# A change to a kernel

A Trainium2 kernel in raw Bass. Each change is traced through the code before it is run; then its result is given, and at the end why.

## The inputs

From the reference program:

~~~python
kernel_name = 'mk_lm_tower_d1_tok_ids1024_r4_df337a'
~~~

The reference program's inputs, by name, type and shape:

~~~text
x: int32 [8, 512]
L0_tok_weight: float32 [8000, 256]
L0_attn_w_aq: float32 [256, 8, 128]
L0_attn_w_ak: float32 [256, 8, 128]
L0_attn_w_av: float32 [256, 8, 128]
L0_attn_w_ao: float32 [8, 128, 256]
L0_ffn_Wr: float32 [256, 8]
L0_ffn_W1: float32 [8, 256, 1024]
L0_ffn_b1: float32 [8, 1024]
L0_ffn_W2: float32 [8, 1024, 256]
L0_ffn_b2: float32 [8, 256]
~~~

## The kernel

This version passes the check below. Parts that the changes do not touch are left out, as marked.

~~~python
import concourse.bass as bass
from concourse import mybir
from concourse.alu_op_type import AluOpType as ALU
from contextlib import ExitStack
F32 = mybir.dt.float32
F32R = mybir.dt.float32r
BF16 = mybir.dt.bfloat16
I32 = mybir.dt.int32
ACT = mybir.ActivationFunctionType
AX = mybir.AxisListType
P = 128
B, T, M = 8, 512, 256
H, D = 8, 128
VOCAB = 8000
N = B * T
TB = T // P
KT = M // P
NB = N // P
E, DI, TOPK = 8, 1024, 1024
EPS = 1e-5
EARLY = 2
ROWS = [(3, 0, 0, 0), (2, 1, 0, 512), (1, 0, 0, 896), (0, 0, 256, 1152)]
P_COL = {ib: col for ib, _, _, col in ROWS}
ROW_AT = {ib: k for k, (ib, _, _, _) in enumerate(ROWS)}
# ... lines 25 to 29 left out
def build_attention(nc, a, ident, h2, x2, wr, early_lT, shared):
    ctx = ExitStack()
    with ctx:
# ... lines 33 to 36 left out
        w_qkv = {k: [sb(f"w{k}_{p}", [P, KT, H * D], F32R) for p in ("hi", "lo")] for k in "qkv"}
        w_o = [sb(f"wo_{p}", [P, H, M], F32R) for p in ("hi", "lo")]
        rope_t = sb("rope_t", [P, 2, T])
        mask_row = sb("mask_row", [P, T], BF16)
        neg_half = sb("neg_half", [P, TB])
        ids = sb("ids", [P, TB], I32)
        emb = sb("emb", [P, TB, M])
        emb_res = sb("emb_res", [P, TB, M])
        xn = h2
        stats = sb("stats", [P, TB, 6])
        mean_var = sb("mean_var", [P, TB, 2])
        rstd = sb("rstd", [P, TB])
# ... lines 49 to 52 left out
        xT = [sb(f"xT_{p}", [P, KT, T], F32R) for p in ("hi", "lo")]
        q_cos, q_sin = sb("q_cos", [P, T]), sb("q_sin", [P, T])
        k_cos, k_sin = sb("k_cos", [P, T]), sb("k_sin", [P, T])
        qT = [sb(f"qT_{p}", [P, 2, T], F32R) for p in ("hi", "lo")]
        kT_both = sb("kT_both", [P, 2, 2, T], F32R)
        kT = [kT_both[:, p] for p in range(2)]
        first_low = sb("first_low", [P, P])
        v = [sb(f"v_{p}", [P, 2 * TB, 4 * D], F32R) for p in ("hi", "lo")]
        prob = sb("prob", [P, 2, P_COLS])
        mask_f = prob[:, 0, 0:P]
# ... lines 63 to 65 left out
        pT = [sb(f"pT_{p}", [P, P_COLS], F32R) for p in ("hi", "lo")]
        oT = [sb(f"oT_{p}", [P, T], F32R) for p in ("hi", "lo")]
        bank = [ctx.enter_context(nc.psum_tensor(f"bank{i}", [P, 512], F32)) for i in range(8)]
        proj_ps, s_ps, r_ps = bank[0:2], bank[2:4], bank[6:8]
# ... lines 70 to 76 stand in the diff
            out_done r_evac
            early_tr early_copy0 early_copy1 early_logits
            shift_done shift2_done stats2_done aggr2_done var2_eps rstd2_done apart""".split()
        s = {n: sem(n) for n in names} | shared
        block = ctx.enter_context(nc.Block())
        def after(eng, name, count):
            if isinstance(count, int) and count <= 0:
                return
            eng.wait_ge(s[name], count)
# ... lines 86 to 91 left out
            body(B - 1, range(11), lambda h: h < H)
        wsrc = {k: a[f"w{k}"].rearrange("(t p) n -> p t n", p=P) for k in "qkv"}
        wraw = {k: x2[:, 8 * i:8 * i + 8, :].rearrange("p (t g) m -> p t (g m)", t=KT)
                for i, k in enumerate("qkv")}
# ... lines 96 to 111 stand in the diff
            def store_h2(b):
                after(sp, "r_evac", b + 1)
                sp.dma_start(out_b[:, bass.ds(b * TB, TB), :], h2[:]).then_inc(s["h2_out"], 16)
            def store_x2(b):
                after(sp, "x2_ready", TB * (b + 1))
                sp.dma_start(rows_b[:, bass.ds(b * TB, TB), 0:M], x2[:, bass.ds(b * TB, TB), :])\
                    .then_inc(s["x2_out"], 16)
            def body(b, slots, ok):
# ... lines 120 to 126 stand in the diff
                if not (isinstance(b, int) and b == 0):
                    store_x2(b - 1)
            batches(sp, body)
            store_h2(B - 1)
# ... lines 131 to 137 stand in the diff
                after(pool, "xn_ready", b)
                alone(pool)
# ... lines 140 to 146 stand in the diff
                nc.gpsimd.tensor_scalar(rstd[:], mean_var[:, :, 1], EPS, None, ALU.add)\
                    .then_inc(s["var_eps"], 1)
                after(pool, "var_eps", b + 1)
                nc.gpsimd.tensor_tensor(rstd[:], rstd[:], neg_half[:], ALU.pow)\
                    .then_inc(s["rstd_done"], 1)
# ... lines 152 to 159 left out
            def norm(b, h, ks):
                alone(pool)
                for k in ks:
                    ib, _, _, col = ROWS[k]
                    pr = prob[:, h % 2, col:col + (ib + 1) * P]
                    nc.gpsimd.tensor_scalar(pr, pr, row_inv[:, h % 2, k:k + 1], 1.0,
                                            ALU.mult, ALU.mult).then_inc(s["norm_done"], 1)
            def add(b, h, x):
                n = b * H + h
                if x == "q":
                    cos, sin = q_cos, q_sin
                    after(pool, "q_swap", n + 1)
                    nc.gpsimd.tensor_tensor(sin[:], sin[:], rope_t[:, 1, :], ALU.mult)\
                        .then_inc(s["q_sin"], 1)
                    after(pool, "q_sin", n + 1)
                else:
                    cos, sin = k_cos, k_sin
                    after(pool, "k_rope", n + 1)
                nc.gpsimd.tensor_tensor(cos[:], cos[:], sin[:], ALU.add).then_inc(s[f"{x}_add"], 1)
            def low(b, h, x):
                n = b * H + h
                cos, out = (q_cos, qT) if x == "q" else (k_cos, kT)
                after(pool, f"{x}_hi", n + 1)
                nc.gpsimd.tensor_tensor(out[1][:, h % 2, :], cos[:], out[0][:, h % 2, :].bitcast(F32),
                                        ALU.subtract).then_inc(s[f"{x}_lo"], 1)
# ... lines 185 to 190 stand in the diff
                    live = ok(h) and h < H
                    if live:
                        add(b, h, "q")
                    if ok(h - 2):
# ... lines 195 to 205 left out
                    if h == 3 and not (isinstance(b, int) and b == 0):
                        rsqrt2(b - 1)
                    if len(slots) == H and h == 5:
                        rsqrt(b + 1)
            batches(pool, body)
        @block.scalar
# ... lines 212 to 224 stand in the diff
                w = (ib + 1) * P
                after(act, "s_min", TB * n + k + 1)
                pr = prob[:, h % 2, col:col + w]
                nc.scalar.activation(pr, pr, ACT.Exp,
                                     bias=row_min[:, h % 2, k:k + 1], scale=-1.0,
                                     accum_out=row_sum[:, h % 2, k:k + 1]).then_inc(s["exp_done"], 1)
            def t_high(b, h, f):
# ... lines 232 to 236 left out
                hi_of(pT[0][:, col:col + w], t_ps[f][:, 0:w], "t_hi")
            def qk_high(b, h, x):
# ... lines 239 to 242 left out
                hi_of(out[0][:, h % 2, :], cos[:], f"{x}_hi")
            def swap(b, h):
# ... lines 245 to 247 left out
                nc.scalar.activation(q_sin[0:64, :], proj_ps[0][64:128, :], ACT.Copy)
                nc.scalar.activation(q_sin[64:128, :], proj_ps[0][0:64, :], ACT.Copy)\
                    .then_inc(s["q_swap"], 1)
            def early_copy(g):
                after(act, "early_tr", KT * g + 1)
                after(act, "q_lo" if g else "q_add", B * H)
                nc.scalar.activation(early_xT[g][0][:], proj_ps[0][:], ACT.Copy)\
# ... lines 255 to 259 left out
            def scaled(out, in_, rstd_of, shift_of, tb):
                return nc.scalar.activation(out, in_, ACT.Identity, bias=shift_of[:, tb:tb + 1],
                                            scale=rstd_of[:, tb:tb + 1])
            def normalise(b):
                after(act, "shift_done", b)
                after(act, "h2_out", 16 * (b - 1))
                after(act, "xt_tr", KT * b)
                for tb in range(TB):
                    last = scaled(xn[:, tb, :], emb[:, tb, :], rstd, shift, tb)
# ... lines 269 to 276 stand in the diff
            def v_high(b, h, i):
# ... lines 278 to 296 stand in the diff
                        normalise(b + 1)
                    if ok(h - 1):
                        exp(b, h - 1, 0)
                    if h == 9:
                        early_copy(1)
                    if ok(h - 3):
                        after(act, "o_done", n - 3 + 1)
                        after(act, "out_done", n - 3)
                        hi_of(oT[0][:], o_ps[:], "o_hi")
                    if ok(h - 2):
                        t_high(b, h - 2, 0)
                    if len(slots) == H and h == 7:
                        xt(b + 1)
# ... lines 310 to 314 left out
                    if isinstance(b, int) and b == 0 and h == 0:
                        act.wait_ge(s["wo_in"], 16)
                        hi_of(w_o[0][:], wraw_o, "w_hi")
# ... lines 318 to 329 left out
            batches(act, body)
        @block.vector
        def _(dve):
            def low_of(out, in_, hi, name):
# ... lines 334 to 340 stand in the diff
                after(dve, "stats_done", TB * (b + 1))
                alone(dve)
                for tb in range(TB):
                    last = nc.vector.bn_aggr(mean_var[:, tb, :], stats[:, tb, :])
                last.then_inc(s["aggr_done"], 1)
# ... lines 346 to 354 stand in the diff
                nc.vector.scalar_tensor_tensor(shift[:], mean_var[:, :, 0], -1.0, rstd[:],
                                               ALU.mult, ALU.mult).then_inc(s["shift_done"], 1)
# ... lines 357 to 363 stand in the diff
                after(dve, "q_lo", n)
                nc.vector.tensor_tensor(q_cos[:], proj_ps[0][:], rope_t[:, 0, :], ALU.mult)\
                    .then_inc(s["q_mul"], 1)
            def turn_k(b, h):
                n = b * H + h
                ps = proj_ps[1]
                after(dve, "k_proj", n + 1)
                after(dve, "k_lo", n)
                nc.vector.tensor_tensor(k_cos[:], ps[:], rope_t[:, 0, :], ALU.mult)
                nc.vector.tensor_tensor(k_sin[0:64, :], ps[64:128, :], rope_t[0:64, 1, :], ALU.mult)
                nc.vector.tensor_tensor(k_sin[64:128, :], ps[0:64, :], rope_t[64:128, 1, :], ALU.mult)\
                    .then_inc(s["k_rope"], 1)
            def t_low(b, h, f):
# ... lines 377 to 380 left out
                low_of(pT[1][:, col:col + w], t_ps[f][:, 0:w], pT[0][:, col:col + w], "t_lo")
            def minimum(b, h, k):
# ... lines 383 to 385 left out
                added = mask_row[:, T - w:T]
# ... lines 387 to 389 left out
                nc.vector.tensor_tensor_reduce(prob[:, h % 2, col:col + w], s_ps[bk][:, pc:pc + w],
                                               added, scale=-1.0 / D, scalar=3e38,
# ... lines 392 to 394 left out
            def first_row_low(b, h):
                _, bk, pc, _ = ROWS[3]
                nc.vector.tensor_tensor(first_low[:], s_ps[bk][:, pc + P:pc + 2 * P], mask_row[:, T - P:T],
                                        ALU.add).then_inc(s["s_first"], 1)
            def inverse(b, h, lo, hi):
                nc.vector.reciprocal(row_inv[:, h % 2, lo:hi], row_sum[:, h % 2, lo:hi])\
                    .then_inc(s["inv_done"], 1)
            def evacuate(b):
                after(dve, "out_done", H * (b + 1))
                after(dve, "res_in", 16 * (b + 1))
                after(dve, "xt_tr", KT * (b + 2) if not isinstance(b, int) or b < B - 1 else KT * B)
                for i in range(2):
                    last = nc.vector.tensor_tensor(
                        h2[:, 2 * i:2 * i + 2, :],
                        r_ps[i][:].rearrange("p (t m) -> p t m", m=M),
                        emb_res[:, 2 * i:2 * i + 2, :], ALU.add)
                last.then_inc(s["r_evac"], 1)
            def stats2_of(b, blocks):
                after(dve, "r_evac", b + 1)
                for tb in blocks:
                    last = nc.vector.bn_stats(stats2[:, tb, :], h2[:, tb, :])
                last.then_inc(s["stats2_done"], 1)
            def aggregate2(b):
                after(dve, "stats2_done", 2 * b + 2)
                alone(dve)
                for tb in range(TB):
                    last = nc.vector.bn_aggr(mean_var2[:, tb, :], stats2[:, tb, :])
                last.then_inc(s["aggr2_done"], 1)
            def shift2_of(b):
                after(dve, "rstd2_done", b + 1)
                after(dve, "x2_ready", TB * b)
                nc.vector.scalar_tensor_tensor(shift2[:], mean_var2[:, :, 0], -1.0, rstd2[:],
                                               ALU.mult, ALU.mult).then_inc(s["shift2_done"], 1)
            def layernorm2(b, h, half):
                if isinstance(b, int) and b == 0 or h >= H:
# ... lines 430 to 432 left out
            def side_work(b, h, more, half):
                blocks = range(2 * half, 2 * half + 2)
                layernorm2(b, h, half)
                if more and h == 5:
                    stats_of(b + 1, blocks)
                    if half:
                        aggregate(b + 1)
            def early_copy(g):
# ... lines 441 to 457 stand in the diff
                    live = ok(h) and h < H
                    if live:
                        rope_q(b, h)
# ... lines 461 to 471 left out
                    if h == 4 and not (isinstance(b, int) and b == 0):
# ... lines 473 to 478 left out
                    if ok(h - 3):
                        after(dve, "o_hi", n - 3 + 1)
                        low_of(oT[1][:], o_ps[:], oT[0][:], "o_lo")
                    if ok(h - 2):
                        t_low(b, h - 2, 0)
# ... lines 484 to 493 stand in the diff
                        after(dve, "s_done", 3 * (n - 1) + 3)
                        first_row_low(b, h - 1)
                        minimum(b, h - 1, 2)
# ... lines 497 to 508 left out
                    if h == 3 and not (isinstance(b, int) and b == 0):
# ... lines 510 to 514 left out
        def _(pe):
            PARTS = [(0, 0), (0, 1), (1, 0)]
            def products(out, pairs, start=True, stop=True):
                todo = [(l[i], r[j]) for l, r in pairs for i, j in PARTS]
                for c, (l, r) in enumerate(todo):
# ... lines 520 to 525 stand in the diff
                    after(pe, "k_rope" if kt else "q_swap", b * H)
                    for tb in range(TB):
                        last = nc.tensor.transpose(proj_ps[kt][:, tb * P:(tb + 1) * P],
                                                   xn[:, tb, kt * P:(kt + 1) * P], ident[:])
                    last.then_inc(s["xt_tr"], 1)
            def project(b, h, x):
                n = b * H + h
# ... lines 533 to 538 stand in the diff
                    after(pe, "v_lo", 2 * TB * b + 2)
                else:
                    after(pe, "k_rope", n)
                products(ps[:], [([w[:, kt, h * D:(h + 1) * D] for w in w_qkv[x]],
                                  [t[:, kt, :] for t in xT]) for kt in range(KT)])\
                    .then_inc(s[f"{x}_proj"], 1)
# ... lines 545 to 552 stand in the diff
                n = b * H + h
                for k in ks:
                    ib, bk, pc, _ = ROWS[k]
                    w = (ib + 1) * P
                    if ib == 0:
                        ql = [q[:, h % 2, 0:P] for q in qT]
                        nc.tensor.matmul(s_ps[bk][:, pc:pc + 2 * P], ql[0], kT_both[:, :, h % 2, 0:P],
                                         start=True, stop=False)
                        last = nc.tensor.matmul(s_ps[bk][:, pc:pc + P], ql[1], kT[0][:, h % 2, 0:P],
                                                start=False, stop=True)
                        continue
                    last = products(s_ps[bk][:, pc:pc + w],
# ... lines 565 to 567 left out
            def turn(b, h, f):
                n = b * H + h
                after(pe, "o_lo" if f == 1 else "t_lo", n if f == 1 else 3 * n + f // 2)
                for c, (jb, ib) in enumerate(T_FILLS[f][0]):
                    col = P_COL[ib] + jb * P
                    last = nc.tensor.transpose(t_ps[f][:, c * P:(c + 1) * P],
                                               prob[:, h % 2, col:col + P], ident[:])
                last.then_inc(s["t_done"], 1)
            def weigh(b, h):
# ... lines 577 to 579 left out
                after(pe, "v_lo", 2 * TB * b + TB * (g + 1) if 0 <= h < H
                      else 2 * TB * (b - 1) + TB * (g + 1))
                order = [0, 2, 3, 1]
                for jb in order:
                    if jb == order[-1]:
                        after(pe, "t_lo", 3 * n + 3)
                    w = T - jb * P
                    c = (h % 4) * D
                    last = products(o_ps[:, jb * P:T],
                                    [([x[:, g * TB + jb, c:c + D] for x in v],
                                      [x[:, PT_COL[jb]:PT_COL[jb] + w] for x in pT])],
                                    start=jb == 0, stop=jb == order[-1])
                last.then_inc(s["o_done"], 1)
            def output(b, h, half):
# ... lines 594 to 601 stand in the diff
                    last = products(r_ps[half][:, (ib % 2) * M:(ib % 2 + 1) * M],
                                    [([x[:, ib * P:(ib + 1) * P] for x in oT],
                                      [w[:, hh, :] for w in w_o])],
                                    start=hh == 0 and ib % 2 == 0,
# ... lines 606 to 608 left out
            def early_turn(g):
                after(pe, "x2_ready", TB * (g + 1))
                after(pe, "v_lo", 2 * TB * B)
                for kt in range(KT):
                    if g == 0:
                        after(pe, "k_rope" if kt else "q_swap", B * H)
                    else:
                        after(pe, f"early_copy{kt}", g)
                    for tb in range(TB):
                        last = nc.tensor.transpose(proj_ps[kt][:, tb * P:(tb + 1) * P],
                                                   x2[:, TB * g + tb, kt * P:(kt + 1) * P], ident[:])
                    last.then_inc(s["early_tr"], 1)
            def early_product(g):
                pe.wait_ge(s["wr_in"], 16)
                after(pe, "s_min", TB * B * H)
                for kt in range(KT):
                    after(pe, f"early_copy{kt}", g + 1)
# ... lines 626 to 643 stand in the diff
                        after(pe, "k_lo", n)
                        after(pe, "s_min", TB * (n - 1))
                        scores(b, h - 1, [0])
                        scores(b, h - 1, [1])
                    if h == 9:
                        early_turn(1)
                    if ok(h - 3):
                        weigh(b, h - 3)
                    if ok(h - 2):
# ... lines 653 to 659 stand in the diff
                    if len(slots) == H and h == 7:
                        xt(b + 1)
                    if ok(h - 1):
                        after(pe, "s_min", TB * (n - 1) + 1)
# ... lines 664 to 670 left out
                    if ok(h - 2):
                        after(pe, "norm_done", TB * (n - 2) + 4)
                        turn(b, h - 2, 1)
                    if ok(h - 3):
# ... lines 675 to 680 stand in the diff
HALF = 512
DT = DI // P
ROW = M + E
def build_middle(nc, a, ident, h2, x2, wr, early_lT, score, score_rows, shared):
    ctx = ExitStack()
    with ctx:
# ... lines 687 to 694 left out
        stats, mean_var = sb("r_stats", [P, TB, 6]), sb("r_mean_var", [P, TB, 2])
        rstd, neg_half = sb("r_rstd", [P, TB]), sb("r_neg_half", [P, TB])
# ... lines 697 to 745 left out
        raw1, raw2 = sb("raw1", [P, KT, DI]), sb("raw2", [P, DT, M])
        w1 = [[sb(f"w1_{i}{p}", [P, KT, DI], F32R) for p in ("hi", "lo")] for i in range(2)]
        w2 = [[sb(f"w2_{i}{p}", [P, DT, M], F32R) for p in ("hi", "lo")] for i in range(2)]
# ... lines 749 to 754 left out
        xT = [[sb(f"e_xT{i}{p}", [P, KT, TOPK], F32R) for p in ("hi", "lo")] for i in range(2)]
        hid = sb("hid", [P, 2, HALF])
        hT = [sb(f"hT_{p}", [P, 4, HALF], F32R) for p in ("hi", "lo")]
# ... lines 758 to 761 left out
        r_xT = [y[i][:].rearrange("p (k t) m -> p k (t m)", k=KT) for i in range(2)]
# ... lines 763 to 772 left out
        def after(eng, name, count):
            if isinstance(count, int) and count <= 0:
                return
            eng.wait_ge(s[name], count)
# ... lines 777 to 790 left out
        def hT_at(part, e, t):
            if e == E - 1 and t >= DT + RING:
                return xT[0][part][:].rearrange("p k (h n) -> p (k h) n", n=HALF)[:, t - DT - RING, :]
            return hT[part][:, t % RING, :]
        @block.sync
        def _(sp):
            def load(e):
                after(sp, "w_lo2", 2 * e)
                sp.dma_start(raw1[:], a["w1"][e].rearrange("(t p) n -> p t n", p=P))\
                    .then_inc(s["raw_in"], 16)
                sp.dma_start(raw2[:], a["w2"][e].rearrange("(t p) m -> p t m", p=P))\
                    .then_inc(s["raw_in"], 16)
            sp.dma_start(groups_f[:], a["groups"][:, :, :]).then_inc(s["c_in"], 16)
            sp.dma_start(b1_rows[:], a["b1"].rearrange("e (t p) -> (e t) p", p=P))\
                .then_inc(s["c_in"], 16)
            load(0)
            sp.wait_ge(s["x2_ready"], NB)
            sp.dma_start(a["rows"].rearrange("(b p) m -> p b m", p=P)[:, NB - TB:NB, 0:M],
                         x2[:, NB - TB:NB, :]).then_inc(s["x2_out"], 16)
            sp.wait_ge(s["r_score"], 2)
            sp.dma_start(a["rows"].rearrange("(b p) m -> p b m", p=P)[:, :, M:ROW],
                         score_rows[:]).then_inc(s["score_out"], 16)
            sp.wait_ge(s["r_tr"], 2 * (NG - EARLY))
            sp.wait_ge(s["x2_out"], 16 * B)
            sp.dma_start(b2, a["b2"].rearrange("(o e) m -> o e m", o=1).to_broadcast([P, E, M]))\
                .then_inc(s["b2_in"], 16)
            experts(sp, lambda e, i, more, more2: load(e + 1) if more else None)
            for half in range(2):
                sp.wait_ge(s[f"added{half}"], 16 * TB * E)
        @block.gpsimd
        def _(pool):
# ... lines 822 to 828 left out
            nc.gpsimd.tensor_scalar(rstd[:], mean_var[:, :, 1], EPS, None, ALU.add)\
                .then_inc(s["r_eps"], 1)
            pool.wait_ge(s["r_eps"], 1)
            nc.gpsimd.tensor_tensor(rstd[:], rstd[:], neg_half[:], ALU.pow)\
# ... lines 833 to 844 left out
            for r, delta in enumerate(DELTAS):
# ... lines 846 to 861 left out
            def add(e, i, half):
# ... lines 863 to 866 left out
                for c in range(TB):
                    nc.gpsimd.tensor_scalar(y[half][:, c, :], y[half][:, c, :],
                                            gate[i][:, TB * half + c:TB * half + c + 1], 1.0,
                                            ALU.mult, ALU.mult).then_inc(s["y_gated"], 1)
# ... lines 871 to 902 left out
        def _(dve):
# ... lines 904 to 914 left out
            def first_low(which, half):
                raw, w = ((raw1, w1), (raw2, w2))[which]
                n = (KT, DT)[which] // 2
                rows = slice(half * n, (half + 1) * n)
                dve.wait_ge(s["w_hi0"], 2 * which + half + 1)
                last = nc.vector.tensor_tensor(w[0][1][:, rows, :], raw[:, rows, :],
                                               w[0][0][:, rows, :].bitcast(F32), ALU.subtract)
                if half:
                    last.then_inc(s["w_lo2"], 1)
            for tb in range(TB):
                last = nc.vector.bn_stats(stats[:, tb, :], h2[:, tb, :])
            chained(last)
            for tb in range(TB):
                last = nc.vector.bn_aggr(mean_var[:, tb, :], stats[:, tb, :])
# ... lines 929 to 932 left out
            for tb in range(TB):
                nc.vector.tensor_scalar(x2[:, NB - TB + tb, :], h2[:, tb, :], mean_var[:, tb, 0:1],
                                        rstd[:, tb:tb + 1], ALU.subtract, ALU.mult)\
                    .then_inc(s["x2_ready"], 1)
            for g in range(EARLY + 2, NG):
                copy_half(g)
                if g == 4:
# ... lines 940 to 949 left out
                    nc.vector.tensor_scalar(groups[:, 2, :], expert_f[:], 0.5, None, ALU.mult)
                    nc.vector.tensor_tensor(groups[:, 1, :], expert_f[:], groups_f[:, 1, :], ALU.mult)\
# ... lines 952 to 963 left out
            nc.vector.tensor_tensor(logit[:], r_l_ps, top[:].unsqueeze(2).to_broadcast([P, NB, E]),
                                    ALU.subtract).then_inc(s["r_exp"], 1)
# ... lines 966 to 968 left out
            nc.vector.tensor_tensor(score[:].rearrange("p e b -> p b e"), logit[:],
                                    total_e[:].unsqueeze(2).to_broadcast([P, NB, E]), ALU.mult)\
                .then_inc(s["r_score"], 1)
            nc.vector.tensor_tensor(score_rows[:], logit[:],
                                    total_e[:].unsqueeze(2).to_broadcast([P, NB, E]), ALU.mult)\
# ... lines 974 to 1001 left out
            for r in range(ITERATIONS):
                counts(r)
                if r + 1 in (SWITCH, ITERATIONS):
# ... lines 1005 to 1007 left out
                    if r + 1 == SWITCH:
                        dve.wait_ge(s["key_parts"], 2)
                        search_step(nc.vector.tensor_scalar(chosen_hi[:], chosen_hi[:], 65536.0, None,
                                                            ALU.mult))
                        dve.wait_ge(s["s_step"], at[0])
                        search_step(nc.vector.scalar_tensor_tensor(key[:], key_hi[:], chosen_hi[:, 0:1],
                                                                   key_lo[:], ALU.subtract, ALU.add))
                        ready.append(at[0])
                else:
                    search_step(nc.vector.scalar_tensor_tensor(cand[:], move[:, r, :], steps[:, 0:1],
                                                               base3[:], ALU.mult, ALU.add))
# ... lines 1019 to 1026 left out
            def prefix(out, marks):
                return nc.vector.tensor_tensor_scan(out, all_ones[:], marks, 0.0, ALU.mult, ALU.add)
# ... lines 1029 to 1033 left out
            nc.vector.scalar_tensor_tensor(before_a, above, -4.0 * TOPK, before_a, ALU.mult, ALU.add)
            dve.wait_ge(s["ranked"], 1)
            chained(nc.vector.tensor_scalar(need[:], l_ps[:, 4:6], -1.0, float(TOPK),
                                            ALU.mult, ALU.add))
            nc.vector.scalar_tensor_tensor(chosen, before_e, need[:, 0:1], equal, ALU.is_le, ALU.mult)
            chained(nc.vector.tensor_scalar(before_e, before_e, need[:, 0:1], need[:, 1:2],
                                            ALU.min, ALU.subtract))
            chained(nc.vector.scalar_tensor_tensor(before_a, chosen, -4.0 * TOPK, before_a,
                                                   ALU.mult, ALU.add))
# ... lines 1043 to 1060 left out
            def one_hots(e):
# ... lines 1062 to 1069 left out
                if e > 0:
                    nc.vector.tensor_scalar(hot_b[:, :, 1, :], hot_b[:, :, 0, :], tok_no[:, 0:1], None,
                                            ALU.mult)
                nc.vector.tensor_tensor(hot_b[:, :, 2, :], hot_b[:, :, 0, :],
                                        blk_no[:].unsqueeze(2).to_broadcast([P, NB, LIST_A]),
                                        ALU.mult).then_inc(s["hot_ready"], 1)
            def write_list(e, i):
# ... lines 1077 to 1079 left out
                nc.vector.scalar_tensor_tensor(list_f[:], l_ps[0:LIST_A, LIST_A:2 * LIST_A], float(P),
                                               list_tok[:], ALU.mult, ALU.add)\
# ... lines 1082 to 1088 left out
            def low(out, in_, hi, name):
                nc.vector.tensor_tensor(out, in_, hi.bitcast(F32), ALU.subtract)\
# ... lines 1091 to 1095 left out
            def first_bias(e, i):
                after(dve, "b1_ready", e + 1)
                after(dve, "h_hi", STEPS * (e - 1))
                nc.vector.tensor_scalar(b1_e[i][:], b1[:, bass.ds(e * DT, DT)], 1.0, None, ALU.mult)\
                    .then_inc(s["b1_ready"], 1)
            def gates(e, i):
# ... lines 1102 to 1104 left out
                nc.vector.tensor_scalar(gate[i][:],
                                        got[i][:, :, bass.ds(e + M, 1)].rearrange("p c o -> p (c o)"),
                                        1.0, None, ALU.mult).then_inc(s["gate_ready"], 1)
            def xt_low(e, i, f):
# ... lines 1109 to 1112 left out
                low(xT[i][1][:, kt, cols], src[:], xT[i][0][:, kt, cols], "e_xt_lo")
# ... lines 1114 to 1133 left out
            def body(e, i, more, more2):
                for t in range(STEPS):
# ... lines 1136 to 1140 left out
                    if isinstance(e, int) and e == 0 and t in (3, 4):
                        xt_low(0, 0, t - 1)
                    if isinstance(e, int) and e == 0 and t == 4:
# ... lines 1144 to 1146 left out
                    if t == LAG and not (isinstance(e, int) and e == 0):
# ... lines 1148 to 1162 left out
            for c in range(TB):
# ... lines 1164 to 1167 left out
                nc.vector.tensor_scalar(y[1][:, c, :], y[1][:, c, :], gate[1][:, TB + c:TB + c + 1], None,
                                        ALU.mult).then_inc(s["last_gated"], 1)
        @block.scalar
        def _(act):
            def hi_of(out, in_, name):
                nc.scalar.activation(out, in_, ACT.Copy).then_inc(s[name], 1)
            def split_weights(e, i, which):
# ... lines 1175 to 1177 left out
                hi_of(w[i][0][:], raw[:], "w_hi2")
            def xt_high(e, i, f):
# ... lines 1180 to 1183 left out
                hi_of(xT[i][0][:, kt, g * HALF:(g + 1) * HALF], src[:], "e_xt_hi")
            def first_high(which, half):
                raw, w = ((raw1, w1), (raw2, w2))[which]
                n = (KT, DT)[which] // 2
                rows = slice(half * n, (half + 1) * n)
                act.wait_ge(s["raw_in"], 32)
                hi_of(w[0][0][:, rows, :], raw[:, rows, :], "w_hi0")
# ... lines 1191 to 1229 left out
            def body(e, i, more, more2):
                after(act, "b1_ready", e + 2)
                for t in range(STEPS):
# ... lines 1233 to 1235 left out
                    if isinstance(e, int) and e == 0 and t in (3, 4):
# ... lines 1237 to 1250 left out
        def _(pe):
            PARTS = [(0, 0), (0, 1), (1, 0)]
            def turn_score():
                for c in range(2):
                    last = nc.tensor.transpose(x_ps[:, c * P:(c + 1) * P],
                                               score[:].rearrange("p e (b c) -> p c (e b)", c=2)[:, c, :],
                                               ident[:])
# ... lines 1258 to 1262 left out
            for g in range(EARLY, NG + 2):
                if g < NG:
                    pe.wait_ge(s["x2_ready"], TB * (g + 1))
                    for kt in range(KT):
                        if g >= EARLY + 2:
                            pe.wait_ge(s[f"r_copy{kt}"], g - EARLY - 1)
                        for tb in range(TB):
                            last = nc.tensor.transpose(r_x_ps[g % 2][kt][:, tb * P:(tb + 1) * P],
                                                       x2[:, TB * g + tb, kt * P:(kt + 1) * P],
                                                       ident[:])
                        last.then_inc(s["r_tr"], 1)
                if EARLY < g <= NG:
# ... lines 1275 to 1277 left out
                    for kt in range(KT):
                        pe.wait_ge(s[f"r_copy{kt}"], u - EARLY + 1)
                        last = nc.tensor.matmul(r_lT_ps[u % 2], wr[:, kt, :], r_xT[u % 2][:, kt, :],
                                                start=kt == 0, stop=kt == KT - 1)
                    last.then_inc(s["r_logitsT"], 1)
                if g >= 2:
# ... lines 1284 to 1288 left out
                    for tb in range(TB):
                        src = early_lT[u] if u < EARLY else r_lT[u % 2]
                        last = nc.tensor.transpose(r_l_ps[:, TB * u + tb, :],
                                                   src[:, tb * P:(tb + 1) * P], ident[0:E, 0:E])
                    last.then_inc(s["r_logits_done"], 1)
                if g == 3:
                    pe.wait_ge(s["c_in"], 32)
                    nc.tensor.transpose(x_ps[:, 0:E * DT], b1_rows[:], ident[0:E * DT, 0:E * DT])\
# ... lines 1297 to 1309 left out
            for k, terms in enumerate([((0, 0), (1, 1)), ((1, 0), (1, 1))]):
                for n, (which, col) in enumerate(terms):
# ... lines 1312 to 1315 left out
            for c in range(2):
                last = nc.tensor.transpose(x_ps[:, c * P:(c + 1) * P], rank[:, c, :], ident[:])
# ... lines 1318 to 1337 left out
            def up(e, i, t):
# ... lines 1339 to 1341 left out
                todo = [(w1[i][x][:, kt, dt * P:(dt + 1) * P],
# ... lines 1343 to 1403 left out
def build(nc, a):
    ctx = ExitStack()
    with ctx:
# ... lines 1407 to 1411 left out
        ident = sb("ident", [P, P])
        shared = {n: ctx.enter_context(nc.semaphore(n))
                  for n in "wr_in x2_ready h2_out x2_out score_out early_done".split()}
        with (nc.sbuf_tensor("x2", [P, NB, M], F32) as x2, nc.sbuf_tensor("h2", [P, TB, M], F32) as h2,
# ... lines 1416 to 1420 left out
def kernel(x, L0_tok_weight, L0_attn_w_aq, L0_attn_w_ak, L0_attn_w_av, L0_attn_w_ao,
# ... lines 1422 to 1429 left out
    rope = np.stack([np.concatenate([cos, cos]), np.concatenate([-sin, sin])], 1)
# ... lines 1431 to 1452 left out
~~~

## The check

Each version is built for the chip and then run in the instruction-level simulator with its race detector on. The run must end, and the outputs must be finite and agree with the reference within bounds. A version can fail by a data race, a semaphore race, a deadlock, NaN or inf, wrong values, a read of memory that it has not written, or a refusal by the build. The simulator fills memory that was never written with NaN and refuses most reads of bytes that still belong to an earlier tile.

## Change 1, to the kernel above

~~~diff
--- before.py
+++ after.py
@@ -70,7 +70,8 @@
         o_ps, t_ps = bank[4], [bank[5], bank[4], bank[5]]
         early_xT = [[q_sin, k_sin], [q_cos, k_cos]]
         early_ps = [s_ps[1], s_ps[0]]
-        names = """wq_in wk_in wv_in wo_in tables_in mask_ready w_hi w_lo consts
+        names = """wqa_in wqb_in wka_in wkb_in wva_in wvb_in wo_in ident_in mask_in rope_in mask_zero mask_ready w_hi w_lo va_lo wo_lo
+            first_emb0 first_emb1 first_emb2 first_emb3 first_xn consts
             ids_in emb_in res_in stats_done aggr_done var_eps rstd_done xn_ready xt_tr xt_hi xt_lo
             q_proj k_proj v_proj q_mul q_swap q_sin k_rope q_add k_add q_hi k_hi q_lo k_lo v_hi v_lo
             s_done s_first s_min exp_done inv_done norm_done t_done t_hi t_lo o_done o_hi o_lo
@@ -96,16 +97,26 @@
         wraw_o = x2[:, 24:32, :]
         out_b = a["out"].rearrange("(b p) m -> p b m", p=P)
         rows_b = a["rows"].rearrange("(b p) m -> p b m", p=P)
+        def piece(x, part):
+            return x[:, :, 0:H * D // 2] if part == "a" else x[:, :, H * D // 2:H * D]
+        def v_bank(b, h, i):
+            return r_ps[i if h == 0 else h - 1] if b == 0 and h < 3 else proj_ps[i]
         @block.sync
         def _(sp):
+            def load(k, part):
+                sp.dma_start(piece(wraw[k], part), piece(wsrc[k], part)).then_inc(s[f"w{k}{part}_in"], 16)
             sp.dma_start(ids[:], a["ids"][0]).then_inc(s["ids_in"], 16)
-            sp.dma_start(wraw["q"], wsrc["q"]).then_inc(s["wq_in"], 16)
-            sp.dma_start(ident[:], a["ident"][:, :]).then_inc(s["tables_in"], 16)
-            sp.dma_start(mask_f, a["mask"][:, :]).then_inc(s["tables_in"], 16)
-            sp.dma_start(rope_t[:], a["rope"][:, :, :]).then_inc(s["tables_in"], 16)
-            sp.wait_ge(s["emb_in"], 16 * TB)
-            for k in "kv":
-                sp.dma_start(wraw[k], wsrc[k]).then_inc(s[f"w{k}_in"], 16)
+            load("q", "a")
+            sp.dma_start(ident[:], a["ident"][:, :]).then_inc(s["ident_in"], 16)
+            sp.dma_start(mask_f, a["mask"][:, :]).then_inc(s["mask_in"], 16)
+            load("k", "a")
+            sp.dma_start(rope_t[:], a["rope"][:, :, :]).then_inc(s["rope_in"], 16)
+            for tb in range(TB):
+                sp.wait_ge(s[f"first_emb{tb}"], 16)
+            load("v", "a")
+            load("v", "b")
+            load("q", "b")
+            load("k", "b")
             sp.dma_start(wraw_o, a["wo"].rearrange("h d m -> d h m")).then_inc(s["wo_in"], 16)
             sp.dma_start(wr[:], a["wr"].rearrange("(t p) e -> p t e", p=P))\
                 .then_inc(s["wr_in"], 16)
@@ -120,7 +131,7 @@
                 if not (isinstance(b, int) and b == 0):
                     store_h2(b - 1)
                 after(sp, "r_evac", b)
-                after(sp, "emb_in", (b + 1) * 16 * TB)
+                after(sp, "emb_in", b * 16 * TB)
                 sp.dma_start(emb_res[:], emb[:]).then_inc(s["res_in"], 16)
                 if len(slots) == H:
                     sp.dma_start(ids[:], a["ids"][b + 1]).then_inc(s["ids_in"], 16)
@@ -131,7 +142,7 @@
         @block.gpsimd
         def _(pool):
             nc.gpsimd.memset(neg_half[:], -0.5).then_inc(s["consts"], 1)
-            nc.gpsimd.memset(mask_row[:, 0:T - P], 0.0).then_inc(s["mask_ready"], 1)
+            nc.gpsimd.memset(mask_row[:, 0:T - P], 0.0).then_inc(s["mask_zero"], 1)
             def gather(b, blocks):
                 after(pool, "ids_in", (b + 1) * 16)
                 after(pool, "res_in", b * 16)
@@ -140,7 +151,7 @@
                 for tb in blocks:
                     pool.indirect_dma_start(emb[:, tb, :], None, a["emb"][:, :],
                                             bass.IndirectOffsetOnAxis(ids[:, tb:tb + 1], 0))\
-                        .then_inc(s["emb_in"], 16)
+                        .then_inc(s["emb_in" if b > 0 else f"first_emb{tb}"], 16)
             def rsqrt(b):
                 after(pool, "aggr_done", b + 1)
                 alone(pool)
@@ -185,6 +196,11 @@
             pool.wait_ge(s["consts"], 1)
             gather(0, range(TB))
             rsqrt(0)
+            pool.wait_ge(s["w_hi"], 3)
+            pool.wait_ge(s["xn_ready"], 1)
+            nc.gpsimd.tensor_tensor(piece(w_qkv["v"][1], "a"), piece(wraw["v"], "a"),
+                                    piece(w_qkv["v"][0], "a").bitcast(F32), ALU.subtract)\
+                .then_inc(s["va_lo"], 1)
             def body(b, slots, ok):
                 for h in slots:
                     n = b * H + h
@@ -212,13 +228,18 @@
         def _(act):
             def hi_of(out, in_, name):
                 nc.scalar.activation(out, in_, ACT.Copy).then_inc(s[name], 1)
-            act.wait_ge(s["tables_in"], 48)
+            def split_high(k, part):
+                act.wait_ge(s[f"w{k}{part}_in"], 16)
+                hi_of(piece(w_qkv[k][0], part), piece(wraw[k], part), "w_hi")
+            split_high("q", "a")
+            split_high("k", "a")
+            act.wait_ge(s["mask_in"], 16)
             nc.scalar.activation(mask_row[:, T - P:T], mask_f, ACT.Copy, scale=-float(D))\
                 .then_inc(s["mask_ready"], 1)
             def xt(b):
                 for kt in range(KT):
                     after(act, "xt_tr", KT * b + kt + 1)
-                    hi_of(xT[0][:, kt, :], proj_ps[kt][:], "xt_hi")
+                    hi_of(xT[0][:, kt, :], (proj_ps if b else s_ps)[kt][:], "xt_hi")
             def exp(b, h, k):
                 n = b * H + h
                 ib, bk, pc, col = ROWS[k]
@@ -269,8 +290,10 @@
                 last.then_inc(s["xn_ready"], 1)
             def normalise2(b):
                 after(act, "shift2_done", b + 1)
-                if isinstance(b, int) and b == 0:
-                    act.wait_ge(s["w_lo"], 4)
+                if b == 0:
+                    act.wait_ge(s["w_lo"], 5)
+                    act.wait_ge(s["va_lo"], 1)
+                    act.wait_ge(s["wo_lo"], H)
                 for tb in range(TB):
                     scaled(x2[:, b * TB + tb, :], h2[:, tb, :], rstd2, shift2, tb)\
                         .then_inc(s["x2_ready"], 1)
@@ -278,19 +301,19 @@
                 t = V_SLOT[h][i]
                 after(act, "v_proj", 2 * TB * b + t + 1)
                 after(act, "o_done", (b - 1) * H + 4 * (t // TB) + 4)
-                hi_of(v[0][:, t, :], proj_ps[i][:], "v_hi")
-            for k in "qk":
-                act.wait_ge(s[f"w{k}_in"], 16)
-                hi_of(w_qkv[k][0][:], wraw[k], "w_hi")
+                hi_of(v[0][:, t, :], v_bank(b, h, i)[:], "v_hi")
+            split_high("v", "a")
             xt(0)
-            act.wait_ge(s["wv_in"], 16)
-            hi_of(w_qkv["v"][0][:], wraw["v"], "w_hi")
+            split_high("v", "b")
             def body(b, slots, ok):
                 for h in slots:
                     n = b * H + h
                     live = ok(h) and h < H
                     if live:
                         swap(b, h)
+                    if b == 0 and h == 0:
+                        split_high("q", "b")
+                        split_high("k", "b")
                     if h == 5 and not (isinstance(b, int) and b == 0):
                         normalise2(b - 1)
                     if len(slots) == H and h == 7:
@@ -334,7 +357,7 @@
                 nc.vector.tensor_tensor(out, in_, hi.bitcast(F32), ALU.subtract)\
                     .then_inc(s[name], 1)
             def stats_of(b, blocks):
-                after(dve, "emb_in", (b + 1) * 16 * TB)
+                after(dve, "emb_in", b * 16 * TB)
                 for tb in blocks:
                     nc.vector.bn_stats(stats[:, tb, :], emb[:, tb, :]).then_inc(s["stats_done"], 1)
             def aggregate(b):
@@ -346,9 +369,16 @@
             def first_normalise():
                 after(dve, "rstd_done", 1)
                 for tb in range(TB):
-                    last = nc.vector.tensor_scalar(xn[:, tb, :], emb[:, tb, :], mean_var[:, tb, 0:1],
-                                                   rstd[:, tb:tb + 1], ALU.subtract, ALU.mult)
-                last.then_inc(s["xn_ready"], 1)
+                    nc.vector.tensor_scalar(xn[:, tb, :], emb[:, tb, :], mean_var[:, tb, 0:1],
+                                            rstd[:, tb:tb + 1], ALU.subtract, ALU.mult)\
+                        .then_inc(s["xn_ready" if tb == TB - 1 else "first_xn"], 1)
+            def split_low(k, part, hi):
+                after(dve, "w_hi", hi)
+                low_of(piece(w_qkv[k][1], part), piece(wraw[k], part), piece(w_qkv[k][0], part), "w_lo")
+            def wo_low(heads):
+                after(dve, "w_hi", 7)
+                for h in heads:
+                    low_of(w_o[1][:, h, :], wraw_o[:, h, :], w_o[0][:, h, :], "wo_lo")
             def shift_of(b):
                 after(dve, "rstd_done", b + 1)
                 after(dve, "xn_ready", b)
@@ -357,7 +387,7 @@
             def xt(b):
                 for kt in range(KT):
                     after(dve, "xt_hi", KT * b + kt + 1)
-                    low_of(xT[1][:, kt, :], proj_ps[kt][:], xT[0][:, kt, :], "xt_lo")
+                    low_of(xT[1][:, kt, :], (proj_ps if b else s_ps)[kt][:], xT[0][:, kt, :], "xt_lo")
             def rope_q(b, h):
                 n = b * H + h
                 after(dve, "q_proj", n + 1)
@@ -441,17 +471,22 @@
                 after(dve, "early_tr", KT * g + 2)
                 after(dve, "k_lo" if g else "k_add", B * H)
                 nc.vector.tensor_copy(early_xT[g][1][:], proj_ps[1][:]).then_inc(s["early_copy1"], 1)
-            dve.wait_ge(s["mask_ready"], 2)
-            stats_of(0, range(TB))
-            aggregate(0)
+            for tb in range(TB):
+                dve.wait_ge(s[f"first_emb{tb}"], 16)
+                nc.vector.bn_stats(stats[:, tb, :], emb[:, tb, :]).then_inc(s["stats_done"], 1)
+                if tb == 1:
+                    split_low("q", "a", 1)
+                if tb > 0:
+                    dve.wait_ge(s["stats_done"], tb)
+                    nc.vector.bn_aggr(mean_var[:, tb - 1, :], stats[:, tb - 1, :])
+            dve.wait_ge(s["stats_done"], TB)
+            nc.vector.bn_aggr(mean_var[:, TB - 1, :], stats[:, TB - 1, :]).then_inc(s["aggr_done"], 1)
             first_normalise()
-            after(dve, "w_hi", 1)
-            low_of(w_qkv["q"][1][:], wraw["q"], w_qkv["q"][0][:], "w_lo")
+            split_low("k", "a", 2)
             xt(0)
-            after(dve, "w_hi", 2)
-            low_of(w_qkv["k"][1][:], wraw["k"], w_qkv["k"][0][:], "w_lo")
-            after(dve, "w_hi", 3)
-            low_of(w_qkv["v"][1][:], wraw["v"], w_qkv["v"][0][:], "w_lo")
+            dve.wait_ge(s["mask_zero"], 1)
+            dve.wait_ge(s["mask_ready"], 1)
+            dve.wait_ge(s["rope_in"], 16)
             def body(b, slots, ok):
                 for h in slots:
                     n = b * H + h
@@ -484,10 +519,14 @@
                     if live:
                         for i, t in enumerate(V_SLOT[h]):
                             after(dve, "v_hi", 2 * TB * b + t + 1)
-                            low_of(v[1][:, t, :], proj_ps[i][:], v[0][:, t, :], "v_lo")
-                    if isinstance(b, int) and b == 0 and h == 1:
-                        after(dve, "w_hi", 4)
-                        low_of(w_o[1][:], wraw_o, w_o[0][:], "w_lo")
+                            low_of(v[1][:, t, :], v_bank(b, h, i)[:], v[0][:, t, :], "v_lo")
+                    if b == 0 and h == 1:
+                        split_low("v", "b", 4)
+                    if b == 0 and h == 3:
+                        split_low("q", "b", 5)
+                        split_low("k", "b", 6)
+                    if b == 0 and h >= 2:
+                        wo_low({2: (0,), 3: (1,), 4: (2, 3), 5: (4, 5), 6: (6,), 7: (7,)}[h])
                     if len(slots) == H and h == 7:
                         xt(b + 1)
                     if ok(h - 1):
@@ -520,6 +559,25 @@
                     last = nc.tensor.matmul(out, l, r, start=start and c == 0,
                                             stop=stop and c == len(todo) - 1)
                 return last
+            def warm(n):
+                for _ in range(n):
+                    nc.tensor.matmul(o_ps[:, 0:3 * P], mask_row[:, 0:P], mask_row[:, 0:3 * P],
+                                     start=True, stop=True)
+            def first_xt():
+                for tb in range(TB):
+                    after(pe, "first_xn" if tb < TB - 1 else "xn_ready", tb + 1 if tb < TB - 1 else 1)
+                    for kt in range(KT):
+                        last = nc.tensor.transpose(s_ps[kt][:, tb * P:(tb + 1) * P],
+                                                   xn[:, tb, kt * P:(kt + 1) * P], ident[:])
+                        if tb == TB - 1:
+                            last.then_inc(s["xt_tr"], 1)
+            def first_project():
+                todo = [(kt, 0, x) for kt in range(KT) for x in range(2)] + [(kt, 1, 0) for kt in range(KT)]
+                for c, (kt, z, x) in enumerate(todo):
+                    pe.wait_ge(s[("xt_hi", "xt_lo")[z]], kt + 1)
+                    last = nc.tensor.matmul(proj_ps[0][:], w_qkv["q"][x][:, kt, 0:D], xT[z][:, kt, :],
+                                            start=c == 0, stop=c == len(todo) - 1)
+                last.then_inc(s["q_proj"], 1)
             def xt(b):
                 after(pe, "xn_ready", b + 1)
                 for kt in range(KT):
@@ -533,6 +591,8 @@
                 ps = proj_ps[0 if x == "q" else 1]
                 if h == 0:
                     after(pe, "xt_lo", KT * (b + 1))
+                elif b == 0 and h < 4:
+                    after(pe, "q_swap" if x == "q" else "k_rope", n)
                 elif x == "q":
                     after(pe, "v_lo", 2 * TB * b + V_SLOT[h - 1][-1] + 1)
                 elif h == 1:
@@ -545,8 +605,11 @@
             def values(b, h, i):
                 n = b * H + h
                 g, jb = divmod(V_SLOT[h][i], TB)
-                after(pe, "k_rope" if i else "q_swap", n + 1)
-                products(proj_ps[i][:], [([t[:, kt, jb * P:(jb + 1) * P] for t in xT],
+                if b == 0 and h < 3:
+                    after(pe, "v_lo", h)
+                else:
+                    after(pe, "k_rope" if i else "q_swap", n + 1)
+                products(v_bank(b, h, i)[:], [([t[:, kt, jb * P:(jb + 1) * P] for t in xT],
                                           [w[:, kt, g * 512:(g + 1) * 512] for w in w_qkv["v"]])
                                          for kt in range(KT)]).then_inc(s["v_proj"], 1)
             def scores(b, h, ks):
@@ -594,8 +657,10 @@
                 n = b * H + h
                 hh = h % H
                 after(pe, "o_lo", n + 1)
-                if isinstance(b, int) and b == 0 and h == 0:
-                    pe.wait_ge(s["w_lo"], 4)
+                if n < H:
+                    pe.wait_ge(s["wo_lo"], n + 1)
+                if n == 0:
+                    pe.wait_ge(s["v_lo"], 4)
                 if hh == 0:
                     after(pe, "r_evac", b if h >= 0 else b - 1)
                 for ib in (2 * half, 2 * half + 1):
@@ -626,18 +691,31 @@
                     last = nc.tensor.matmul(early_ps[g][0:E, :], wr[:, kt, :], early_xT[g][kt][:],
                                             start=kt == 0, stop=kt == KT - 1)
                 last.then_inc(s["early_logits"], 1)
-            pe.wait_ge(s["tables_in"], 48)
-            xt(0)
+            pe.wait_ge(s["mask_zero"], 1)
+            pe.wait_ge(s["ids_in"], 16)
+            warm(12)
+            for tb, n in enumerate((4, 4, 4, 2)):
+                pe.wait_ge(s[f"first_emb{tb}"], 16)
+                warm(n)
+            pe.wait_ge(s["aggr_done"], 1)
+            warm(4)
+            pe.wait_ge(s["rstd_done"], 1)
+            warm(3)
+            pe.wait_ge(s["ident_in"], 16)
+            first_xt()
             def body(b, slots, ok):
                 for h in slots:
                     n = b * H + h
                     live = ok(h) and h < H
                     if live:
-                        if isinstance(b, int) and b == 0 and h == 0:
-                            pe.wait_ge(s["w_lo"], 1)
-                        project(b, h, "q")
-                        if isinstance(b, int) and b == 0 and h == 0:
-                            pe.wait_ge(s["w_lo"], 2)
+                        if b == 0 and h in (0, 4):
+                            pe.wait_ge(s["w_lo"], 1 if h == 0 else 4)
+                        if n == 0:
+                            first_project()
+                        else:
+                            project(b, h, "q")
+                        if b == 0 and h in (0, 4):
+                            pe.wait_ge(s["w_lo"], 2 if h == 0 else 5)
                         project(b, h, "k")
                     if ok(h - 1):
                         after(pe, "q_lo", n)
@@ -653,7 +731,9 @@
                         after(pe, "norm_done", TB * (n - 2) + 2)
                         turn(b, h - 2, 0)
                     if live:
-                        if isinstance(b, int) and b == 0 and h == 0:
+                        if b == 0 and h == 0:
+                            pe.wait_ge(s["va_lo"], 1)
+                        if b == 0 and h == 3:
                             pe.wait_ge(s["w_lo"], 3)
                         for i in range(len(V_SLOT[h])):
                             values(b, h, i)
@@ -675,6 +755,8 @@
                         output(b, h - 3, 1)
                     if ok(h - 2):
                         turn(b, h - 2, 2)
+                    if b == 0 and h < 2:
+                        warm(6)
             batches(pe, body)
 LIST_A = 32
 CH = TOPK // P
~~~

### Trace

1. Diff, in order.
- `names`: `wq_in wk_in wv_in tables_in` go. Per-half weight semaphores, `ident_in mask_in rope_in mask_zero va_lo wo_lo first_emb0..3 first_xn` come.
- `piece`, `v_bank`: half of the 1024 columns; r_ps (banks 6, 7) for b=0, h<3, else proj_ps.
- sync: half loads, `first_emb` waits, `emb_in` target one batch lower.
- gpsimd: `mask_zero`, renamed gather semaphore, v "a" low part.
- scalar: split order, `xt` from s_ps at b=0, `normalise2` waits, `v_high` bank.
- vector: per-block statistics, `first_xn`, `split_low`, `wo_low`, moved table waits.
- tensor: `warm` on o_ps (bank 4), `first_xt` on s_ps (banks 2, 3), `first_project`, new waits in `project`, `values`, `output`.

2. Are all removed names gone? Printed users of `wq_in`, `wk_in`, `wv_in` and `tables_in` are all replaced. `mask_ready` now reaches only 1, and the vector queue waits for 1 plus `mask_zero` 1. These counts agree.

3. Embedding counts. Gather 0 raises `first_emb0..3` to 16 each; gather 1 raises `emb_in` to 64, gather 7 to 448. `stats_of(1)` waits `1*16*4 = 64`, and `stats_of(7)` waits 448. SP at b=0 waits nothing on `emb_in`, but has already passed all four `first_emb` waits before the v loads. So `emb_res` reads landed data, and reloading `ids` cannot overtake gather 0. Each early semaphore has one DMA, so no partial increments mix.

4. First statistics. `bn_stats` gives `stats_done` 1, 2, 3, 4. At tb=1 the wait is for 1, then `bn_aggr` reads block 0; at tb=3 the wait is for 3 and block 2 is read; the last wait is 4. `aggr_done` sits on the last aggregate. The Trainium skill describes VectorE as strict FIFO, and GpSimd consumes `mean_var` only after that increment. The interposed `split_low("q", "a", 1)` needs `w_hi` 1, which ACT gives after `wqa_in`; SP issues that load before any wait. No cycle forms.

5. Normalising. Blocks 0, 1, 2 give `first_xn` 1, 2, 3, block 3 gives `xn_ready` 1. `first_xt` waits 1, 2, 3, then `xn_ready` 1. It writes `s_ps[kt]`; only the last block's two transposes raise `xt_tr` to 1 and 2. When ACT reads bank 2 on `xt_tr` 1, PE can still write bank 3 only. DVE reads bank 2 after `xt_hi` 1 while ACT reads bank 3. No bank has two engines at once.

6. Does a score write to banks 2 or 3 overtake `xt`? `first_project` waits `xt_lo` 2 on PE before `scores` at h=1. Its six terms are hi·hi and lo·hi for both kt, then hi·lo for both: the three products of `PARTS`. `c == 0` alone starts, the sixth stops. The value is right up to order of addition.

7. Weight counts. ACT emits `w_hi`: qa 1, ka 2, va 3, vb 4, qb 5, kb 6, wo 7. DVE waits 1, 2, 4, 5, 6 and 7 under the matching names; GpSimd waits 3 for va. DVE emits `w_lo`: qa 1, ka 2, vb 3, qb 4, kb 5. PE needs 1 and 2 at h=0, 3 at h=3, 4 and 5 at h=4. Heads 0 to 3 occupy columns 0:512, so part "a" suffices until h=4.

8. Does h<3 really use only v columns 0:512? `V_SLOT` is not printed. The two banks at h=0 and single bank at h=1 and h=2 fit tiles (0,1), (2), (3), and tile 4, with g=1, at h=3. The original wait `2 * TB * b + 2` for k at h=1, and plain `k_rope` later, support this. Tile 4 then meets `w_lo` 3.

9. r_ps reuse. h=0 puts tiles 0 and 1 in banks 6 and 7. h=1 writes bank 6 after `v_lo` 1, h=2 writes bank 7 after `v_lo` 2. Output n=0 comes at h=3 with `v_lo` 4, so tiles 2 and 3 are evacuated. ACT and DVE index the same `v_bank`, and `v_lo` follows `v_hi`.

10. proj_ps reuse. q at h=1..3 waits `q_swap` n, k waits `k_rope` n. At h=3 tile 4 goes to proj_ps[0] after `q_swap` 4; q at h=4 waits `v_lo` 5. Whether `q_swap` covers the DVE read in `q_mul` depends on lines 245-247, left out. ACT and DVE read the same bank there, so an order is needed already, and `values` already used `q_swap` as its release. The same lines carry the `rope_in` order to GpSimd: DVE waits `rope_in` before `q_mul`, and GpSimd reads `rope_t` after `q_swap`. This rests partly on unseen lines.

11. `wo_lo` totals by slot: h=2 1, h=3 2, h=4 4, h=5 6, h=6 7, h=7 8. Output n is at slot n+3 and needs n+1: slot 3 needs 1, slot 5 needs 3 of 4, slot 7 needs 5 of 6. Heads 5 to 7 fall in batch 1 and need 6 to 8. DVE slot 2 needs `w_hi` 7 from ACT slot 0. No circular wait appears.

12. x2 overwrites. `normalise2(0)` waits `w_lo` 5, `va_lo` 1 and `wo_lo` H = 8. Those cover every low reader of the raw weights; the high readers precede them. It runs in batch 1, slot 5, after DVE finished batch 0's splits. GpSimd's v subtraction waits `xn_ready`, which depends only on its earlier `rsqrt(0)`, so it cannot block itself.

13. `warm` reads `mask_row[:, 0:384]`, exactly the memset region, after `mask_zero`. ACT writes 384:512. Output is 384 fp32 in one bank, both operands BF16. Bank 4 is otherwise first used by `turn(..., 1)` at h=2; the last `warm(6)` is at the end of h=1 on the same in-order PE queue. No ACT or DVE reader exists then. Later groups start with their own start flag.

14. Identity is waited on before `first_xt`; `mask_f` is read by ACT after `mask_in`, and DVE overwrites `prob` only after `mask_ready`. GpSimd's new subtraction uses SBUF only, as its unit must.

15. Is `b` ever a register value? `b == 0`, `b > 0` and `n < H` drop the `isinstance` guard. If the `n < H` branch were taken at n = 8, it would wait `wo_lo` 9, beyond its maximum of 8, and hang. The loop in lines 86-91 is left out. The old `isinstance(b, int) and b == 0` inside `normalise2(b - 1)` could act only if the body ran with integer 1, and `n < H` is meaningful for batch 1 as an integer. Integer batches fit best, though not proved.

16. Weighing: no printed count fails. The riskiest new access is the v tiles in r_ps, closed against output by `pe.wait_ge(s["v_lo"], 4)`. The leftover risk is the hidden batch loop and the hidden `swap` waits. The forecast is that the version should pass.

Verdict before the run: it passes the check (chance of passing: 76 in 100).

### Result

The version passed the check. It also gave the right result on a Trainium2 chip.

## Why change 1 passed

A near version failed with a semaphore race:

~~~text
SemaphoreRace: Activation (I-1523) increments semaphore 116:mask_ready from 1 to 2 and is not ordered after PE (I-6140)'s wait for it >= 1, which can be met by Pool (I-130) (incremented it to 1) and also by this update: on hardware the wait may pass after either.
~~~

From that version to this one:

~~~diff
--- before.py
+++ after.py
@@ -71,5 +71,5 @@
         early_xT = [[q_sin, k_sin], [q_cos, k_cos]]
         early_ps = [s_ps[1], s_ps[0]]
-        names = """wqa_in wqb_in wka_in wkb_in wva_in wvb_in wo_in ident_in mask_in rope_in mask_ready w_hi w_lo va_lo wo_lo
+        names = """wqa_in wqb_in wka_in wkb_in wva_in wvb_in wo_in ident_in mask_in rope_in mask_zero mask_ready w_hi w_lo va_lo wo_lo
             first_emb0 first_emb1 first_emb2 first_emb3 first_xn consts
             ids_in emb_in res_in stats_done aggr_done var_eps rstd_done xn_ready xt_tr xt_hi xt_lo
@@ -143,5 +143,5 @@
         def _(pool):
             nc.gpsimd.memset(neg_half[:], -0.5).then_inc(s["consts"], 1)
-            nc.gpsimd.memset(mask_row[:, 0:T - P], 0.0).then_inc(s["mask_ready"], 1)
+            nc.gpsimd.memset(mask_row[:, 0:T - P], 0.0).then_inc(s["mask_zero"], 1)
             def gather(b, blocks):
                 after(pool, "ids_in", (b + 1) * 16)
@@ -485,5 +485,6 @@
             split_low("k", "a", 2)
             xt(0)
-            dve.wait_ge(s["mask_ready"], 2)
+            dve.wait_ge(s["mask_zero"], 1)
+            dve.wait_ge(s["mask_ready"], 1)
             dve.wait_ge(s["rope_in"], 16)
             def body(b, slots, ok):
@@ -691,5 +692,5 @@
                                             start=kt == 0, stop=kt == KT - 1)
                 last.then_inc(s["early_logits"], 1)
-            pe.wait_ge(s["mask_ready"], 1)
+            pe.wait_ge(s["mask_zero"], 1)
             pe.wait_ge(s["ids_in"], 16)
             warm(12)
~~~

The easiest place to break was the new early consumer of `mask_row`. `warm` reads `mask_row[:, 0:3 * P]`, columns 0 to 383, which Pool's memset writes. ACT writes the other 128 columns, and nothing orders those two producers.

In the near version both raised `mask_ready`, and PE waited for 1. The message states the rule: PE's `>= 1` can be met by Pool's increment (I-130) and also by Activation's (I-1523), which is not ordered after that wait; nor is it ordered after Pool's increment. Had ACT's come first, PE could have read columns not yet zeroed.

This version gives the memset its own `mask_zero`. `pe.wait_ge(s["mask_zero"], 1)` can then be met by one increment only. ACT's copy alone raises `mask_ready`, and DVE waits for 1 on each.

The kernel before the change had both increments on `mask_ready`, but its printed waiter was DVE at 2, the full total, which needs both. PE waited on `tables_in` at 48 instead, also a full total.

Harm from the near race on a chip was not run. The printed warm products go to `o_ps`, and `weigh` later restarts that bank with `start=jb == 0`, so wrong output from it looks unlikely.

The trace in hindsight. Step 13 decided it: `warm` reads "exactly the memset region, after `mask_zero`". Step 2 recounted the split semaphore, but no step said why one shared `mask_ready` would race.

Step 11 is false in "slot 7 needs 5 of 6": `wo_lo` totals 7 after slot 6 and 8 after slot 7, so the wait for 5 still holds. Step 12 is false in "depends only on its earlier `rsqrt(0)`": `xn_ready` also follows the gathers and DVE's `split_low("q", "a", 1)`, which needs `w_hi` 1 from ACT; no cycle results.

Steps 8, 10 and 15 rested on left-out lines (`V_SLOT`, the `swap` waits, the batch loop). The pass settles that none of these fails the check.

To carry over. When a change adds a wait for part of a semaphore's total, check that unordered increments from different engines cannot each meet it; if they can, give the consumer a semaphore that only its producer raises, or wait for the full total.
